# Last 37 scan tiles: g rows by DMA into freed row slots, and a third PSUM bank pair for the decay tiles

A Trainium2 kernel in raw Bass, reviewed for correctness before it was run.

## The reference

~~~python
import numpy as np
import jax
import jax.numpy as jnp
def _softmax(x, axis=-1):
    return jax.nn.softmax(x, axis=axis)
def _gelu(x):
    return jax.nn.gelu(x, approximate=True)
def _silu(x):
    return jax.nn.silu(x)
def _sigmoid(x):
    return jax.nn.sigmoid(x)
def _layernorm(x, axis=-1, eps=1e-05):
    m = jnp.mean(x, axis=axis, keepdims=True)
    v = jnp.var(x, axis=axis, keepdims=True)
    return (x - m) / jnp.sqrt(v + eps)
def _scatter_add(tgt, idx, src, axis=0):
    return tgt.at[idx].add(src)
def _segment_sum(src, seg, n):
    return jax.ops.segment_sum(src, seg, n)
kernel_name = 'mk_prb_d1_jaxref_r8_bf7ebf'
def setup_inputs(seed: int=0):
    np.random.seed(seed)
    _w = jnp.asarray
    def _L0_attn_setup():
        import jax, jax.numpy as jnp
        import numpy as np
        DIM = 256
        STATE = 64
        DT_RANK = 128
        CHUNK = 64
        key = jax.random.key(seed)
        ks = jax.random.split(key, 8)
        B, L, D, N, R = (4, 256, DIM, STATE, DT_RANK)
        x = jax.random.normal(ks[0], (B, L, D), dtype=jnp.float32)
        norm_w = jnp.ones((D,), jnp.float32)
        norm_b = jnp.zeros((D,), jnp.float32)
        x_proj_w = jax.random.normal(ks[1], (R + 2 * N, D), jnp.float32) * (1.0 / np.sqrt(D))
        dt_proj_w = jax.random.normal(ks[2], (D, R), jnp.float32) * (1.0 / np.sqrt(R))
        dt_proj_b = jax.random.normal(ks[3], (D,), jnp.float32) * 0.01
        A_log = jnp.log(jnp.tile(jnp.arange(1, N + 1, dtype=jnp.float32)[None, :], (D, 1)))
        D_param = jnp.ones((D,), jnp.float32)
        out_proj_w = jax.random.normal(ks[4], (D, D), jnp.float32) * (1.0 / np.sqrt(D))
        return {'x': x, 'norm_w': norm_w, 'norm_b': norm_b, 'x_proj_w': x_proj_w, 'dt_proj_w': dt_proj_w, 'dt_proj_b': dt_proj_b, 'A_log': A_log, 'D_param': D_param, 'out_proj_w': out_proj_w}
    _L0_attn_in = _L0_attn_setup()
    def _L0_ffn_setup():
        import jax, jax.numpy as jnp
        import numpy as np
        from jax import lax
        HIDDEN = 256
        N_EXPERTS = 64
        TOP_K = 6
        N_GROUP = 8
        TOPK_GROUP = 4
        MOE_INTER = 128
        SHARED_INTER = 512
        ROUTED_SCALE = 2.5
        def relu2(x):
            r = jax.nn.relu(x)
            return r * r
        def _route(x2d, gate_w, gate_bias):
            T = x2d.shape[0]
            logits = jnp.einsum('th,eh->te', x2d.astype(jnp.float32), gate_w.astype(jnp.float32))
            scores = jax.nn.sigmoid(logits)
            scores_b = scores + gate_bias[None, :]
            grp = scores_b.reshape(T, N_GROUP, N_EXPERTS // N_GROUP)
            grp_score = lax.top_k(grp, 2)[0].sum(axis=-1)
            _, gidx = lax.top_k(grp_score, TOPK_GROUP)
            gmask = jax.nn.one_hot(gidx, N_GROUP, dtype=jnp.float32).sum(axis=1)
            emask = jnp.repeat(gmask, N_EXPERTS // N_GROUP, axis=1)
            masked = jnp.where(emask > 0, scores_b, -jnp.inf)
            _, eidx = lax.top_k(masked, TOP_K)
            w = jnp.take_along_axis(scores, eidx, axis=1)
            w = w / (w.sum(axis=-1, keepdims=True) + 1e-20) * ROUTED_SCALE
            route_w = jnp.zeros((T, N_EXPERTS), jnp.float32).at[jnp.arange(T)[:, None], eidx].set(w)
            return route_w
        key = jax.random.key(seed)
        ks = jax.random.split(key, 7)
        s_h = 1.0 / np.sqrt(HIDDEN)
        s_i = 1.0 / np.sqrt(MOE_INTER)
        s_s = 1.0 / np.sqrt(SHARED_INTER)
        return {'hidden_states': jax.random.normal(ks[0], (2, 64, HIDDEN), jnp.float32), 'gate_w': jax.random.normal(ks[1], (N_EXPERTS, HIDDEN), jnp.float32) * s_h, 'gate_bias': jax.random.normal(ks[2], (N_EXPERTS,), jnp.float32) * 0.1, 'w_up_shared': jax.random.normal(ks[3], (HIDDEN, SHARED_INTER), jnp.float32) * s_h, 'w_down_shared': jax.random.normal(ks[4], (SHARED_INTER, HIDDEN), jnp.float32) * s_s, 'w1_experts': jax.random.normal(ks[5], (N_EXPERTS, HIDDEN, MOE_INTER), jnp.float32) * s_h, 'w2_experts': jax.random.normal(ks[6], (N_EXPERTS, MOE_INTER, HIDDEN), jnp.float32) * s_i}
    _L0_ffn_in = _L0_ffn_setup()
    _d = {'L0_attn_x': _L0_attn_in['x'], 'L0_attn_norm_w': _L0_attn_in['norm_w'], 'L0_attn_norm_b': _L0_attn_in['norm_b'], 'L0_attn_x_proj_w': _L0_attn_in['x_proj_w'], 'L0_attn_dt_proj_w': _L0_attn_in['dt_proj_w'], 'L0_attn_dt_proj_b': _L0_attn_in['dt_proj_b'], 'L0_attn_A_log': _L0_attn_in['A_log'], 'L0_attn_D_param': _L0_attn_in['D_param'], 'L0_attn_out_proj_w': _L0_attn_in['out_proj_w'], 'L0_ffn_gate_w': _L0_ffn_in['gate_w'], 'L0_ffn_gate_bias': _L0_ffn_in['gate_bias'], 'L0_ffn_w_up_shared': _L0_ffn_in['w_up_shared'], 'L0_ffn_w_down_shared': _L0_ffn_in['w_down_shared'], 'L0_ffn_w1_experts': _L0_ffn_in['w1_experts'], 'L0_ffn_w2_experts': _L0_ffn_in['w2_experts']}
    _x0 = _d['L0_attn_x']
    _d['L0_attn_x'] = jax.random.normal(jax.random.fold_in(jax.random.key(seed), 1), (2, 1024, 256), dtype=_x0.dtype)
    del _x0
    return _d
def reference(L0_attn_x, L0_attn_norm_w, L0_attn_norm_b, L0_attn_x_proj_w, L0_attn_dt_proj_w, L0_attn_dt_proj_b, L0_attn_A_log, L0_attn_D_param, L0_attn_out_proj_w, L0_ffn_gate_w, L0_ffn_gate_bias, L0_ffn_w_up_shared, L0_ffn_w_down_shared, L0_ffn_w1_experts, L0_ffn_w2_experts):
    def _L0_attn_ref(x, norm_w, norm_b, x_proj_w, dt_proj_w, dt_proj_b, A_log, D_param, out_proj_w):
        import jax, jax.numpy as jnp
        import numpy as np
        DIM = 256
        STATE = 64
        DT_RANK = 128
        CHUNK = 64
        B, L, D = x.shape
        N = STATE
        mu = jnp.mean(x, axis=-1, keepdims=True)
        var = jnp.var(x, axis=-1, keepdims=True)
        xn = (x - mu) / jnp.sqrt(var + 1e-05) * norm_w + norm_b
        proj = xn @ x_proj_w.T
        R = dt_proj_w.shape[1]
        delta, B_ssm, C_ssm = jnp.split(proj, [R, R + N], axis=-1)
        delta = jax.nn.softplus(delta @ dt_proj_w.T + dt_proj_b)
        A = -jnp.exp(A_log)
        c_idx = jnp.arange(L) % CHUNK
        C_used = C_ssm[:, c_idx, :]
        def step(h, inp):
            dt, b, xt, c = inp
            dA = jnp.exp(dt[:, :, None] * A)
            h = dA * h + dt[:, :, None] * b[:, None, :] * xt[:, :, None]
            y = jnp.einsum('bdn,bn->bd', h, c)
            return (h, y)
        h0 = jnp.zeros((B, D, N), x.dtype)
        xs = (jnp.moveaxis(delta, 1, 0), jnp.moveaxis(B_ssm, 1, 0), jnp.moveaxis(xn, 1, 0), jnp.moveaxis(C_used, 1, 0))
        _, ys = jax.lax.scan(step, h0, xs)
        y = jnp.moveaxis(ys, 0, 1)
        return (y + x * D_param) @ out_proj_w.T
    def _L0_ffn_ref(hidden_states, gate_w, gate_bias, w_up_shared, w_down_shared, w1_experts, w2_experts):
        import jax, jax.numpy as jnp
        import numpy as np
        from jax import lax
        HIDDEN = 256
        N_EXPERTS = 64
        TOP_K = 6
        N_GROUP = 8
        TOPK_GROUP = 4
        MOE_INTER = 128
        SHARED_INTER = 512
        ROUTED_SCALE = 2.5
        def relu2(x):
            r = jax.nn.relu(x)
            return r * r
        def _route(x2d, gate_w, gate_bias):
            T = x2d.shape[0]
            logits = jnp.einsum('th,eh->te', x2d.astype(jnp.float32), gate_w.astype(jnp.float32))
            scores = jax.nn.sigmoid(logits)
            scores_b = scores + gate_bias[None, :]
            grp = scores_b.reshape(T, N_GROUP, N_EXPERTS // N_GROUP)
            grp_score = lax.top_k(grp, 2)[0].sum(axis=-1)
            _, gidx = lax.top_k(grp_score, TOPK_GROUP)
            gmask = jax.nn.one_hot(gidx, N_GROUP, dtype=jnp.float32).sum(axis=1)
            emask = jnp.repeat(gmask, N_EXPERTS // N_GROUP, axis=1)
            masked = jnp.where(emask > 0, scores_b, -jnp.inf)
            _, eidx = lax.top_k(masked, TOP_K)
            w = jnp.take_along_axis(scores, eidx, axis=1)
            w = w / (w.sum(axis=-1, keepdims=True) + 1e-20) * ROUTED_SCALE
            route_w = jnp.zeros((T, N_EXPERTS), jnp.float32).at[jnp.arange(T)[:, None], eidx].set(w)
            return route_w
        orig_shape = hidden_states.shape
        x2d = hidden_states.reshape(-1, HIDDEN)
        shared = jnp.einsum('ti,ih->th', relu2(jnp.einsum('th,hi->ti', x2d, w_up_shared)), w_down_shared)
        route_w = _route(x2d, gate_w, gate_bias)
        h = jnp.einsum('th,ehi->tei', x2d, w1_experts)
        a = relu2(h) * route_w[:, :, None].astype(x2d.dtype)
        routed = jnp.einsum('tei,eih->th', a, w2_experts)
        return (shared + routed).reshape(orig_shape)
    x = L0_attn_x
    xn = _layernorm(x, axis=-1)
    x = x + _L0_attn_ref(xn, L0_attn_norm_w, L0_attn_norm_b, L0_attn_x_proj_w, L0_attn_dt_proj_w, L0_attn_dt_proj_b, L0_attn_A_log, L0_attn_D_param, L0_attn_out_proj_w) + _L0_ffn_ref(xn, L0_ffn_gate_w, L0_ffn_gate_bias, L0_ffn_w_up_shared, L0_ffn_w_down_shared, L0_ffn_w1_experts, L0_ffn_w2_experts)
    return x
_drawn_inputs = setup_inputs
def setup_inputs(seed=0):
    import zlib
    import numpy as np
    out = dict(_drawn_inputs(seed))
    spreads = {'L0_attn_norm_w': (1.0, 0.2), 'L0_attn_norm_b': (0.0, 0.1), 'L0_attn_D_param': (1.0, 0.6)}
    factors = {'L0_attn_dt_proj_b': 8.0}
    for name, (base, spread) in spreads.items():
        noise = np.random.default_rng([zlib.crc32(name.encode()), seed]).standard_normal(out[name].shape)
        drawn = base * np.exp(spread * noise) if base else spread * noise
        out[name] = jnp.asarray(drawn.astype(out[name].dtype))
    for name, factor in factors.items():
        out[name] = (out[name] * factor).astype(out[name].dtype)
    return out
~~~

## The kernel before

This version passed the check below.

Parts that the change does not touch are left out, as marked.

~~~python
import math
import numpy as np
import concourse.bass as bass
from concourse import mybir
from contextlib import ExitStack
P = 128
T = 2048
NBATCH = 2
L = T // NBATCH
D = 256
N = 64
RANK = 128
PERIOD = 64
EXPERTS, TOPK, GROUPS, TOPG = 64, 6, 8, 4
INTER, SHARED = 128, 512
SCALE = 2.5
EPS = 1e-5
BIG = 1e30
TT = T // P
BLK = 8
CH = D // BLK
PAIRS = CH // 2
SL = NBATCH * PAIRS
GRP = 8
PRE = 1
NPRE = 24
LATE = 219
COMB = 2
GATHER0 = 214
PACE, LAG = 2.3, 3
MBUF = 3
NPAIR = 80
SLOTS = (SL * (BLK - 1) - NPRE) // 2
REST = 8
FIRST = 1
AHEAD, PER_SCAN = 48, 2.4
NMT = 2 * NPAIR
NXT = NMT
DLEAD, GLEAD, ULEAD = 2, 4, 3
SUB = 4
NPK = 4
NGS = 4
GSLEAD = 8
YPART = {1: (0, 6), 3: (6, 11), 5: (11, 16)}
YSPREAD = {0: (0, 2), 1: (2, 5), 2: (5, 7), 3: (7, 9), 4: (9, 12), 5: (12, 14), 6: (14, 16)}
assert LATE <= (BLK - 1) * SL + GSLEAD - 1 and NMT >= (T * TOPK + EXPERTS * (P - 1)) // P
PARTS = 3
ROWS = PARTS * 2 * SUB
RING = 18
HALF_TURN = 4 * SL + 21
AGAIN, AGAIN_STEP = 5 * SL + 20, 2
def state_space_and_experts(nc, x, xprojT, dtT, vecs, A_l, outT, gateT, gbias, w_up, w_down, w_exp, out):
    f32, bf16 = mybir.dt.float32, mybir.dt.bfloat16
    i32, u32 = mybir.dt.int32, mybir.dt.uint32
    ALU, ACT, AX = mybir.AluOpType, mybir.ActivationFunctionType, mybir.AxisListType
    ctx = ExitStack()
    with ctx:
        def sb(name, shape, dt=f32):
            return ctx.enter_context(nc.sbuf_tensor(name, shape, dt))
        def sem(name):
            return ctx.enter_context(nc.semaphore(name))
        pk_d = nc.dram_tensor("pk_d", (NBATCH * D // (2 * SUB), P, 512), bf16, kind="Internal").ap()
        xg_d = nc.dram_tensor("xg_d", (NXT * P, D), f32, kind="Internal").ap()
        xs_d = nc.dram_tensor("xs_d", (T, D), f32, kind="Internal").ap()
        yg_d = nc.dram_tensor("yg_d", (NMT * P, D), f32, kind="Internal").ap()
        g_d = nc.dram_tensor("g_d", (D, NBATCH, L), f32, kind="Internal").ap()
        ys_d = nc.dram_tensor("ys_d", (D, NBATCH, L), f32, kind="Internal").ap()
        map_d = nc.dram_tensor("map_d", (2 * P, 1), u32, kind="Internal").ap()
        X = sb("X", [P, TT, D])
        XN = sb("XN", [P, TT, D])
# ... lines 71 to 79 left out
        CB = sb("CB", [P, NBATCH, PERIOD, 32])
        H = sb("H", [P, 2 * GRP, L])
        U = sb("U", [P, 4, L])
        GS = sb("GS", [P, 2, L])
        PK = sb("PK", [P, NPK, 512], bf16)
        sel = sb("sel", [P, SUB, P], bf16)
        YS = sb("YS", [P, 2, P])
        XG = sb("XG", [P, MBUF, 2, D])
        WE = sb("WE", [P, MBUF, 2, 2 * INTER + D])
        W1 = WE[:, :, :, 0:2 * INTER].rearrange("p a u (k i) -> p a u k i", k=2)
        W2 = WE[:, :, :, 2 * INTER:]
        XT = sb("XT", [P, 2, 2, P])
        RL = sb("RL", [P, 2, P])
        AS = sb("AS", [P, 2, P])
        YO = sb("YO", [P, MBUF, 2, D])
        ps = ctx.enter_context(nc.psum_tensor("ps", [P, 8, 512], f32))
# ... lines 96 to 126 left out
        OH = [H[:, 8 + k // 2, k % 2 * 512:(k % 2 + 1) * 512].bitcast(bf16) for k in range(TOPK)]
# ... lines 128 to 227 left out
        s_pk = [sem(f"parts_loaded{n}") for n in range(NPK)]
        s_gs = [sem(f"g_rows_loaded{n}") for n in range(NGS)]
        g_stored = sem("g_stored")
        g_copied = sem("g_copied")
        ga_bcast = sem("ga_bcast")
        s_we = [sem(f"experts_loaded{b}") for b in range(MBUF)]
        sel_ready = sem("sel_ready")
        sel_turned = sem("sel_turned")
        s_ys = [sem(f"y_stored{b}") for b in range(2)]
        s_mx = [sem(f"moe_loaded{b}") for b in range(MBUF)]
        s_mo = [sem(f"moe_stored{b}") for b in range(MBUF)]
        s_y = [sem(f"y_{k}_loaded") for k in ("first_half", "second_half", "last_block", "last_groups")]
        s_g = [sem(f"rows_gathered{b}") for b in range(RING)]
        s_os = [sem(f"out_stored{b}") for b in range(2)]
        def row(n):
            n %= RING
            return WE[:, n // 4, n % 4 // 2, n % 2 * D:(n % 2 + 1) * D] if n < 12 else XG[:, (n - 12) // 2, n % 2, :]
        def at_least_0(value):
            return max(value, 0) if isinstance(value, int) else value
        def vector_tile(i):
            return i < NPRE or i >= LATE or i % 4 == 3
        def on_gpsimd(it, c):
            return not vector_tile(it * SL + c) if isinstance(it, int) else c % 4 != 3
        def by_gpsimd(it, c):
            if isinstance(it, int):
                return sum(not vector_tile(i) for i in range(it * SL + c))
            return (it - PRE) * (SL // 4 * 3) + c // 4 * 3 + min(c % 4, 3)
        def by_vector(it, c):
            if isinstance(it, int):
                return sum(vector_tile(i) for i in range(it * SL + c))
            return NPRE + (it - PRE) * (SL // 4) + c // 4
        def by_dma(it, c):
            if isinstance(it, int):
                return sum(not vector_tile(i) and i % 2 == 0 for i in range(it * SL + c))
            return (it - PRE) * (SL // 2) + (c + 1) // 2
        def by_act(it, c):
            if isinstance(it, int):
                return sum(not vector_tile(i) and i % 4 == 1 for i in range(it * SL + c))
            return (it - PRE) * (SL // 4) + (c + 2) // 4
        def dma_slot(c):
            return c // 2 % NGS
        def act_slot(c):
            return c // 4 % 2
        def g_rows_dma(it, c):
            return on_gpsimd(it, c) and c % 2 == 0
        def g_copy_act(it, c):
            return on_gpsimd(it, c) and c % 4 == 1
        def two_g(it, c):
            return isinstance(it, int) and (it * SL + c < NPRE or it * SL + c >= LATE)
        def half_g(it, c):
            return not two_g(it, c) and not on_gpsimd(it, c)
        def a_tile(c):
            return ps[:, 2 * (c % 2):2 * (c % 2) + 2, :].rearrange("p a c -> p (a c)")
        def copy_step(i, k):
            return {(NPRE + 1, 0): NPRE - 4, (NPRE + 1, 1): NPRE - 3, (NPRE + 5, 0): NPRE - 2}.get((i, k), i - 8 + 2 * k)
        def copies(it, s):
            n = it * SL + s if isinstance(it, int) else 3 * SL + s
            return [(k, i - n + s) for i in range(n, n + 10) for k in range(2)
                    if NPRE <= i < LATE and i % 4 == 1 and copy_step(i, k) == n]
        def spread_out(it):
            return it == 0 or it == BLK - 1
        def scatters_until(i):
            return min(AHEAD + math.ceil(PER_SCAN * (i + 1)), TT * TOPK)
        def gathers_until(i):
            beside = min(max(i + 1 - GATHER0, 0), LATE - 4 - GATHER0)
            return min(beside + math.ceil(PACE * max(i + 5 - LATE, 0)), TT * TOPK)
        ROWS_UNTIL = [0] * (GATHER0 + LAG)
        while ROWS_UNTIL[-1] < TT * TOPK:
            ROWS_UNTIL.append(min(gathers_until(len(ROWS_UNTIL) - LAG), ROWS_UNTIL[-1] // TOPK * TOPK + TOPK))
        def rows_until(i):
            return ROWS_UNTIL[min(max(i, 0), len(ROWS_UNTIL) - 1)]
        def beyond(it, c):
            return isinstance(it, int) and it * SL + c >= BLK * SL
        PAIR_SLOT = [n for n in range(FIRST, SLOTS - 2) if (n - FIRST) % REST != REST - 1][:NPAIR]
# ... lines 302 to 316 left out
        JOBS = ([("xnT", q, "act") for q in range(6)] + [("logit", 0, "act")]
# ... lines 318 to 322 left out
        JN = {(k, q): n for n, (k, q, _) in enumerate(JOBS)}
        BANKS = ([0, 1, 2, 3, 4, 5, 6, 7, 0, 1] + [2, 3, 4, 5, 6, 7, 0, 1] + [2, 3, 4, 5] + [6, 7, 0, 1]
# ... lines 325 to 330 left out
        SH_FIRST, SH_LAST = 4, 24
# ... lines 332 to 336 left out
        def _(sp):
# ... lines 338 to 361 left out
            def load_rates(block_no, b):
                sp.dma_start(Acur[:, b, :], Aneg[:, bass.ds(block_no * PAIRS, PAIRS)]).then_inc(s_acur[b], 16)
            def load_sub(block_no, q):
                sub = q // (PAIRS // SUB) * (D // (2 * SUB)) + q % (PAIRS // SUB)
                sp.dma_start(PK[:, q % NPK, :],
                             pk_d[bass.ds(block_no * (PAIRS // SUB) + sub, 1)].rearrange("s (c r) t -> (s r) c t", r=16))\
                    .then_inc(s_pk[q % NPK], 16)
            def load_g(block_no, c):
                b, pair = c // PAIRS % NBATCH, c % PAIRS
                two_rows = g_d[bass.ds(block_no * CH + 2 * pair, 2), b, :]
                sp.dma_start(gslot[dma_slot(c)], two_rows.unsqueeze(0).broadcast_to((N, 2, L)))\
                    .then_inc(s_gs[dma_slot(c)], 16)
            def store_parts(q, kind, split, first, second):
                h, b = q // 2, q % 2
                sp.wait_ge(first, q + 1)
                sp.wait_ge(second, q + 1)
                sp.wait_ge(split, q + 1)
                for a in range(PARTS):
                    src = prt[q % 2][:, kind, :] if a == 2 else prt3[q % 2][:, 2 * kind + a, :]
                    dst = pk_d.rearrange("s (c k f a) t -> (s c) k f a t", k=2, f=2, a=4)
                    c0 = b * D + h * P
                    sp.dma_start(dst[c0:c0 + P, kind, :, a], src.rearrange("p (f t) -> p f t", f=2))\
                        .then_inc(parts_stored, 16)
            def store_g(q):
                h, b = q // 2, q % 2
                sp.wait_ge(g_done, q + 1)
                sp.dma_start(g_d[h * P:(h + 1) * P, b, :], l_t[q % 2]).then_inc(g_stored, 16)
            sp.wait_ge(aneg_ready, 2)
            load_rates(0, 0)
# ... lines 391 to 435 left out
            def body(it, moe):
                for s in range(SL):
# ... lines 438 to 445 left out
                    if it * SL + s == NPRE + 2 * FIRST - 4:
                        sp.wait_ge(scattered, 16 * TT * TOPK)
                        for p in range(MBUF):
                            load_inputs(p)
                            load_weights(experts_of(p), p)
                    if s % PAIRS == 0:
                        if not beyond(it, s + PAIRS):
                            sp.wait_ge(scan_done, it * SL + s)
                            load_rates(it + s // PAIRS, 1 - s // PAIRS)
                    if s % SUB == 0:
                        q = s // SUB + NPK - 1
                        if not beyond(it, q * SUB):
                            sp.wait_ge(dt_bcast, it * SL + (q - NPK + 1) * SUB + 1)
                            load_sub(it + q // (SL // SUB), q % (SL // SUB))
                    c = s + GSLEAD
                    if not beyond(it, c) and g_rows_dma(it, c):
                        n = by_gpsimd(it, c - 2 * NGS)
                        sp.wait_ge(xs_stored, 16)
                        if not isinstance(n, int) or it * SL + c - 2 * NGS >= NPRE:
                            sp.wait_ge(u_pool, n + 3)
                        load_g(it + c // SL, c % SL)
                    if s % GRP == GRP - 1:
                        F = it * 4 + s // GRP - 1
                        if not (isinstance(F, int) and F < 0):
                            ps_, pblk = ((s - GRP), it) if s >= GRP else (s - GRP + SL, it - 1)
                            store_group(F, pblk, ps_)
                    if it == BLK - 1 and s == 2 * GRP - 1:
                        sp.wait_ge(u_pool, by_gpsimd(BLK, 0) + 2)
                        for par in range(2):
                            sp.wait_ge(s_ys[par], 32 * ((BLK - 1) * 2))
                        sp.dma_start(yT[0:P - CH, 1, :, :], ys_d[P:D - CH, :, :]).then_inc(s_y[1], 16)
                    if it * SL + s == HALF_TURN - 6:
                        for par in range(2):
                            sp.wait_ge(s_ys[par], 32 * BLK)
                        sp.dma_start(yA, ys_d[0:P, :, :]).then_inc(s_y[0], 16)
                    if it == BLK - 1 and s == 26:
                        for par in range(2):
                            sp.wait_ge(s_ys[par], 32 * (BLK * 2 - 1))
                        sp.dma_start(yT[P - CH:, 1, 0, :], ys_d[D - CH:D, 0, :]).then_inc(s_y[2], 16)
                    if moe and s % 2 == 1:
                        n = (it * SL + s - NPRE) // 2
                        done, taken = pair_in(n - 2), pair_in(n)
                        if done is not None and done + MBUF < NPAIR:
                            es = experts_of(done + MBUF)
                            sp.wait_ge(moe_L2, done + 2)
                            load_weights(es, done + MBUF)
                        if taken is not None and taken + MBUF < NPAIR:
                            sp.wait_ge(moe_T, taken + 1)
                            load_inputs(taken + MBUF)
# ... lines 495 to 503 left out
            sp.wait_ge(s_ys[0], 32 * (BLK * 2))
            sp.dma_start(yT[P - CH:P - CH // 2, 1, 1, :], ys_d[D - CH:D - CH // 2, 1, :]).then_inc(s_y[3], 16)
            store_group(BLK * 4 - 1, BLK - 1, SL - GRP)
            sp.wait_ge(s_ys[1], 32 * (BLK * 2))
            sp.dma_start(yT[P - CH // 2:, 1, 1, :], ys_d[D - CH // 2:D, 1, :]).then_inc(s_y[3], 16)
            for k in range(TT):
                sp.wait_ge(out_ready, k + 1)
# ... lines 511 to 513 left out
            for par in range(MBUF):
                sp.wait_ge(s_mo[par], 16 + 16 * len(range(par, NPAIR, MBUF)))
                sp.wait_ge(s_mx[par], 16 * len(range(par, NPAIR, MBUF)))
                sp.wait_ge(s_we[par], 32 * len(range(par, NPAIR, MBUF)))
        @block.gpsimd
        def _(pool):
# ... lines 520 to 527 left out
            nc.gpsimd.memset(onesb, 1.0).then_inc(consts, 1)
            nc.gpsimd.memset(YS[:, 0, 0:1], 0.0).then_inc(u_pool, 2)
            nc.gpsimd.memset(YS[:, 0, 1:2], 0.0).then_inc(moe_L2, 1)
            nc.gpsimd.memset(YS[:, 0, 2:3], 0.0).then_inc(moe_out, 2)
# ... lines 532 to 559 left out
            def body(it):
                for s in range(SL):
                    c = s + GLEAD
                    if not beyond(it, c) and on_gpsimd(it, c):
# ... lines 564 to 566 left out
                        else:
                            pool.wait_ge(g_copied, 2 * by_act(it, c) + 2)
                        pool.wait_ge(scan_done, it * SL + c - 3)
                        b = c // PAIRS % NBATCH
                        nc.gpsimd.tensor_tensor(U[:, c % 4, :], rows, B2[:, b * L:(b + 1) * L],
                                                ALU.mult).then_inc(u_pool, 1)
                    if it <= PRE:
                        i = it * SL + s
                        due = range(scatters_until(i - 1), scatters_until(i))
                        if len(due):
                            pool.wait_ge(scan_done, i + 1)
                        for n in due:
                            scatter(n)
                    i = it * SL + s
                    if i == GATHER0:
                        for par in range(MBUF):
                            pool.wait_ge(s_mo[par], 16 + 16 * len(range(par, NPAIR, MBUF)))
                    due = range(gathers_until(i - 1), gathers_until(i))
                    if len(due):
                        pool.wait_ge(scan_done, i + 1)
                    for n in due:
                        gather(n)
# ... lines 589 to 595 left out
            def weight(k):
                pool.wait_ge(oh_ready, k + 1)
                if k >= 3:
                    pool.wait_ge(wn_summed, k - 2)
                nc.gpsimd.tensor_tensor(weighted[k % 3], OH[k], sc, ALU.mult).then_inc(oh_sc, 1)
            for k in range(TOPK):
                weight(k)
# ... lines 603 to 613 left out
        def _(act):
# ... lines 615 to 621 left out
            def turned_xn2(q):
# ... lines 623 to 625 left out
                nc.scalar.activation(xn2T[:, h, 512 * g4:512 * g4 + 512], ps[:, job_bank(JN["xn2T", q]), :], ACT.Identity,
                                     bias=vec[:, h, 1:2], scale=vec[:, h, 0:1]).then_inc(act_evac, 1)
            def exp_of_logits(q):
                n = JN["logit", q]
# ... lines 630 to 643 left out
            act.wait_ge(w_in, 80)
            nc.scalar.activation(Aneg[:, 0:P], Aneg[:, 0:P], ACT.Exp).then_inc(a_exp, 1)
            normed_again(0)
            for g4 in range(1, 4):
# ... lines 648 to 652 left out
            for q in range(4):
                n = JN["dpre", q]
                act.wait_ge(job_done, n + 1)
                nc.scalar.copy(dpre[:, 512 * q:512 * q + 512], ps[:, job_bank(n), :]).then_inc(act_evac, 1)
            def dt_before_softplus(q):
                h = q // 2
# ... lines 659 to 676 left out
            def exp_of(q):
                act.wait_ge(z_ready, q + 1)
                nc.scalar.activation(e_t[q], e_t[q], ACT.Exp, scale=-1.0).then_inc(exp_ready, 1)
            def first_part(q, kind):
                act.wait_ge(g_done if kind else dt_done, q + 1)
# ... lines 682 to 695 left out
            for q in range(4):
                n = JN["B", q]
                act.wait_ge(job_done, n + 1)
                nc.scalar.copy(B2[:, 512 * q:512 * q + 512], ps[:, job_bank(n), :]).then_inc(act_evac, 1)
            act.wait_ge(sel_ready, 4 * PARTS)
            nc.scalar.copy(sel[:, :, :].rearrange("p j (n h) -> p j h n", h=2),
                           sel_by_half.rearrange("p j (h n) -> p j h n", h=2)).then_inc(sel_turned, 1)
            act.wait_ge(wend_in, 16)
            for h in range(2):
                nc.scalar.activation(dwo[:, h, :], wo[:, h, :], ACT.Copy, scale=vec[:, h, 3:4]).then_inc(dwo_ready, 1)
            def shared_steps(first, last):
                for s in range(first, last):
# ... lines 708 to 720 left out
            for q in range(4):
                n = JN["prefix", q]
                act.wait_ge(job_done, n + 1)
                dst = pos if q < 2 else tot
                nc.scalar.copy(dst[:, 512 * (q % 2):512 * (q % 2) + 512], ps[:, job_bank(n), :]).then_inc(act_evac, 1)
            shared_steps(SH_FIRST, 12)
            log_of_one_plus(0)
# ... lines 728 to 753 left out
            first_part(3, 1)
            shared_steps(22, 23)
            second_part(2, 0)
            second_part(3, 0)
            shared_steps(23, SH_LAST)
            second_part(2, 1)
            second_part(3, 1)
            def decay(it, c):
                b, pair = c // PAIRS % NBATCH, c % PAIRS
                if pair == 0:
                    act.wait_ge(s_acur[b], (it + c // SL + 1) * 16)
                act.wait_ge(dt_bcast, it * SL + c + 1)
                nc.scalar.activation(a_tile(c), a_tile(c), ACT.Exp, scale=Acur[:, b, pair:pair + 1]).then_inc(a_ready, 1)
            def turn(h, b, first, last):
                yv = (yT[:, h, b, :] if h else yA[:, b, :]).rearrange("p (r c) -> p c r", r=PERIOD)[:, first:last, :]
                zv = xnT[:, h, b * L:(b + 1) * L].rearrange("p (c r) -> p c r", r=PERIOD)[:, first:last, :]
                nc.scalar.copy(zv, yv).then_inc(y_turned, 1)
            def scale_ident(m):
                t, k = m // TOPK, m % TOPK
                if m == 0:
                    act.wait_ge(consts, 1)
                    act.wait_ge(slots_ready, TOPK)
                if m == 8:
                    act.wait_ge(s_mo[0], 16 + 16 * len(range(0, NPAIR, MBUF)))
                if t >= 2:
                    act.wait_ge(rows_summed, t - 1)
                nc.scalar.activation(scaled[m % len(scaled)], ident[:, :], ACT.Copy, scale=wn[:, t, k:k + 1])\
                    .then_inc(scaled_ident, 1)
            def keep_sum(t):
                act.wait_ge(rows_summed, t + 1)
                nc.scalar.copy(XN[:, t, :], sums(t)).then_inc(comb, 1)
            def evac_group(F, par):
                if isinstance(F, int) and F < 0:
                    return
                act.wait_ge(y_filled, F + 1)
                act.wait_ge(s_ys[par], at_least_0((F - par) * 16))
                nc.scalar.copy(YS[:, par, :], ps[:, 7, 0:P]).then_inc(y_evac, 1)
            def body(it, moe):
                for s in range(SL):
                    if rows_summed_in(it * SL + s) is not None:
                        keep_sum(rows_summed_in(it * SL + s))
                    if not beyond(it, s + DLEAD):
                        decay(it, s + DLEAD)
                    if it == 0 and s % 2 == 1 and SH_LAST + s // 2 < 2 * TT:
                        shared_steps(SH_LAST + s // 2, SH_LAST + s // 2 + 1)
                    i = s // 2
                    n = (it * SL + s - NPRE) // 2
                    done, middle, taken = ((pair_in(n - k) if moe and s % 2 == 0 else None) for k in (2, 1, 0))
                    if done is not None:
                        outputs(done)
                    if middle is not None:
                        m = middle + 1
                        act.wait_ge(moe_L1, m)
                        nc.scalar.activation(RL[:, :, :], ps[:, 4, 0:2 * P].rearrange("p (u t) -> p u t", u=2), ACT.Relu)\
                            .then_inc(moe_relu, 1)
                        act.wait_ge(moe_relu, m)
                        act.wait_ge(moe_L2, m)
                        nc.scalar.activation(AS[:, :, :], RL[:, :, :], ACT.Square).then_inc(moe_sq, 1)
                    if taken is not None:
                        act.wait_ge(moe_T, taken + 1)
                        nc.scalar.copy(XT[:, :, :, :].rearrange("p u k t -> p (u k t)"), ps[:, 6, :]).then_inc(moe_xT, 1)
                    for k, c in copies(it, s):
                        act.wait_ge(ga_bcast, 2 * by_act(it, c) + k + 1)
                        if k == 0 and not (isinstance(it, int) and it * SL + c - 8 < NPRE):
                            act.wait_ge(u_pool, by_gpsimd(it, c - 8) + 3)
                        nc.scalar.copy(GS[:, act_slot(c), 512 * k:512 * k + 512], ps[:, 5, :]).then_inc(g_copied, 1)
                    n = it * SL + s - HALF_TURN
                    if 0 <= n < 16 and n % 2 == 0:
# ... lines 822 to 834 left out
            def outputs(p):
                act.wait_ge(moe_L2, p + 2)
                act.wait_ge(s_mo[p % MBUF], p // MBUF * 16 + 16)
                nc.scalar.copy(YO[:, p % MBUF, :, :].rearrange("p u d -> p (u d)"), ps[:, 6, :]).then_inc(moe_out, 1)
            for c in range(DLEAD):
                decay(0, c)
# ... lines 841 to 855 left out
        def _(dve):
# ... lines 857 to 861 left out
            V = nc.vector
# ... lines 863 to 873 left out
            link(V.tensor_tensor(nwt[:, 0, :], nwt[:, 0, :], mv[:, :, 1], ALU.mult))
            V.tensor_scalar(rtmp[:, 1, :], nwt[:, 0, :], EPS, None, ALU.add).then_inc(stats_ready, 1)
            dve.wait_ge(sqrt_ready, 1)
            link(V.reciprocal(rstd[:, :, :], rstd[:, :, :]))
# ... lines 878 to 881 left out
            for k in range(TT):
                V.tensor_scalar(XN[:, k, :], X[:, k, :], mv[:, k, 0:1], rstd[:, 0, k:k + 1],
                                ALU.subtract, ALU.mult).then_inc(xn_ready, 1)
            def steps_of_two(h):
                two = (2 * h, 2 * h + 1)
# ... lines 887 to 894 left out
                for q in two:
                    b = q % 2
                    dve.wait_ge(ln_ready, q + 1)
                    link(V.tensor_tensor(l_t[b], l_t[b], u_t[b], ALU.subtract))
                    V.scalar_tensor_tensor(z_t[q], z_t[q], 0.0, l_t[b], ALU.max, ALU.add).then_inc(dt_done, 1)
                    dve.wait_ge(dt_done, q + 1)
                for q in two:
                    b = q % 2
                    V.tensor_tensor(l_t[b], z_t[q], xn2T[:, h, b * L:(b + 1) * L], ALU.mult).then_inc(g_done, 1)
                for q in two:
                    if q >= 2:
# ... lines 906 to 931 left out
            dve.wait_ge(a_exp, 1)
            V.tensor_scalar(Aneg[:, 0:P], Aneg[:, 0:P], -1.0, None, ALU.mult).then_inc(aneg_ready, 1)
            V.memset(Aneg[:, P:], 0.0).then_inc(aneg_ready, 1)
            bc8 = lambda a: a.unsqueeze(2).broadcast_to((P, P, 8))
# ... lines 936 to 971 left out
            for k in range(TOPK):
                dve.wait_ge(oh_sc, k + 1)
                V.tensor_reduce(wn[:, :, k], t64(weighted[k % 3]), AX.X, ALU.add).then_inc(wn_summed, 1)
            dve.wait_ge(wn_summed, TOPK)
            wsum = small[:, 640:656]
# ... lines 977 to 998 left out
            link(V.tensor_scalar(nt, nt, float(P), None, ALU.mult))
            V.tensor_tensor(t64(pos), t64(pos), nt.unsqueeze(1).broadcast_to((P, TT, EXPERTS)), ALU.add).then_inc(pos_ready, 1)
            for c in range(2):
                link(V.tensor_scalar(one, incl, pid[:, c:c + 1], None, ALU.is_le))
# ... lines 1003 to 1015 left out
            for b in range(2):
                n = JN["C", b]
                dve.wait_ge(job_done, n + 1)
                cv = CB[:, b, :, :].rearrange("p (j i) m -> p j (i m)", j=4)
                cp = ps[:, job_bank(n), 0:PERIOD].rearrange("p (j i) -> p j i", j=4)
                V.tensor_scalar(cv[:, :, 0:511:34], cp, parity[:, 0:1], None, ALU.mult)
                V.tensor_scalar(cv[:, :, 1:512:34], cp, parity[:, 1:2], None, ALU.mult).then_inc(dve_evac, 1)
            dve.wait_ge(slots_ready, TOPK)
            steps_of_two(0)
            steps_of_two(1)
            dve.wait_ge(split_g, 4)
            def product(it, c, k):
                b = c // PAIRS % NBATCH
                if two_g(it, c):
                    dve.wait_ge(g_bcast, 2 * by_vector(it, c) + 2)
                    V.tensor_tensor(U[:, c % 4, :].rearrange("p (a c) -> p a c", a=2), ps[:, 4:6, :],
                                    B2[:, b * L:(b + 1) * L].rearrange("p (a c) -> p a c", a=2), ALU.mult)\
                        .then_inc(g_used, 2)
                else:
                    dve.wait_ge(g_bcast, 2 * by_vector(it, c) + k + 1)
                    V.tensor_tensor(U[:, c % 4, 512 * k:512 * k + 512], ps[:, 4, :],
                                    B2[:, b * L + 512 * k:b * L + 512 * k + 512], ALU.mult).then_inc(g_used, 1)
            def scan(it, s):
                i = it * SL + s
                if i == 4:
                    dve.wait_ge(first_t, 4)
                if i == GRP - 1:
                    dve.wait_ge(parts_stored, 16 * 24)
                    dve.wait_ge(g_stored, 16 * 4)
                if s % GRP == 0:
                    dve.wait_ge(y_filled, at_least_0(it * 4 + s // GRP - 1))
                if on_gpsimd(it, s):
                    dve.wait_ge(u_pool, by_gpsimd(it, s) + 3)
                else:
                    dve.wait_ge(g_used, 2 * by_vector(it, s) + 2)
                dve.wait_ge(a_ready, i + 1)
                V.tensor_tensor_scan(H[:, (s // GRP % 2) * GRP + s % GRP, :],
                                     a_tile(s), U[:, s % 4, :], 0.0, ALU.mult, ALU.add).then_inc(scan_done, 1)
            def body(it, moe):
                for s in range(SL):
                    scan(it, s)
                    if not beyond(it, s + 1) and half_g(it, s + 1):
                        product(it, s + 1, 1)
                    if not beyond(it, s + ULEAD) and not on_gpsimd(it, s + ULEAD):
                        product(it, s + ULEAD, 0)
            for c in range(ULEAD):
                product(0, c, 0)
            dve.wait_ge(first_t, 3)
            for it in range(PRE):
                body(it, True)
# ... lines 1066 to 1074 left out
        def _(pe):
            mm = nc.tensor.matmul
            def shared_step(s):
# ... lines 1078 to 1084 left out
                elif i < 2:
                    pe.wait_ge(sh_copied, at_least_0(4 * q - 2 + i + 1))
                elif i < 6:
                    pe.wait_ge(up_sq, 4 * q + i - 1)
# ... lines 1089 to 1167 left out
            def y_rows(F, s, first, last):
# ... lines 1169 to 1171 left out
                if first == 0:
                    pe.wait_ge(scan_done, (F + 1) * GRP)
                    pe.wait_ge(y_evac, F)
                for i in range(first, last):
                    for j in range(4):
                        o = ps[32 * j:32 * j + 32, 7, 0:P].rearrange("p (g c) -> p g c", g=GRP)
                        ins = mm(o, CB[:, b, 16 * j + i, :], hb[:, :, :, 16 * j + i], start=(i == 0), stop=(i == 15))
                if last == 16:
                    ins.then_inc(y_filled, 1)
            def parts_for(it, c):
                q = c // SUB
                pe.wait_ge(s_pk[q % NPK], (it * (SL // SUB // NPK) + q // NPK + 1) * 16)
            def spread(g, c, bank):
                return mm(ps[:, bank, :], sel[32 * g:32 * g + ROWS, c % SUB, :],
                          PK[32 * g:32 * g + ROWS, c // SUB % NPK, :], start=True, stop=True)
            def bcast_dt(it, c):
                parts_for(it, c)
                pe.wait_ge(scan_done, at_least_0(it * SL + c - 1))
                spread(0, c, 2 * (c % 2))
                spread(1, c, 2 * (c % 2) + 1).then_inc(dt_bcast, 1)
            def bcast_g(it, c, k):
                v = by_vector(it, c)
                parts_for(it, c)
                if two_g(it, c):
                    pe.wait_ge(g_used, 2 * v)
                    if it * SL + c >= LATE:
                        pe.wait_ge(moe_relu, NPAIR)
                        pe.wait_ge(g_copied, 2 * by_act(BLK, 0))
                    spread(2, c, 4)
                    spread(3, c, 5).then_inc(g_bcast, 2)
                else:
                    pe.wait_ge(g_used, 2 * v + k)
                    spread(2 + k, c, 4).then_inc(g_bcast, 1)
            def bcast_ga(it, c, k):
                a = by_act(it, c)
                parts_for(it, c)
                if isinstance(it, int) and it * SL + c == NPRE + 1:
                    pe.wait_ge(g_used, 2 * NPRE)
                if k or not isinstance(a, int) or a:
                    pe.wait_ge(g_copied, 2 * a + k)
                spread(2 + k, c, 5).then_inc(ga_bcast, 1)
            def body(it, moe):
                for s in range(SL):
                    i = s // 2
                    n = (it * SL + s - NPRE) // 2
                    done, middle, taken = ((pair_in(n - k) if moe and s % 2 == 0 else None) for k in (2, 1, 0))
                    if not beyond(it, s + DLEAD):
                        bcast_dt(it, s + DLEAD)
                    for k, c in ((1, s + 2), (0, s + GLEAD)):
                        if not beyond(it, c) and half_g(it, c):
                            if moe and pairs_until(n - 1):
                                pe.wait_ge(moe_relu, pairs_until(n - 1))
                            elif isinstance(it, int) and it == BLK - 1:
                                pe.wait_ge(moe_relu, NPAIR)
                            bcast_g(it, c, k)
                    if s % 2 == 1:
                        for k, c in copies(it, s):
                            bcast_ga(it, c, k)
                    if done is not None:
                        second_layer(done, pairs_until(n - 1))
                    if middle is not None:
                        c = s + 3 - s % 4
                        pe.wait_ge(g_used, 2 * by_vector(it, c) + 1 + s % 4 // 2)
                        pe.wait_ge(moe_xT, middle + 1)
                        pe.wait_ge(s_we[middle % MBUF], middle // MBUF * 32 + 32)
# ... lines 1237 to 1248 left out
                    F = it * 4 + s // GRP - 1
# ... lines 1250 to 1261 left out
            def add_row(t, k):
                n = t * TOPK + k
                if n == 0:
                    pe.wait_ge(moe_out, NPAIR + 2)
                    pe.wait_ge(x_again, 16 * TT)
                    pe.wait_ge(y_turned, 8)
# ... lines 1268 to 1293 left out
            def project(t):
                mm(ps[:, t % 7, 0:D], xnT[:, 1, t * P:(t + 1) * P], wo[:, 1, :], start=True, stop=True).then_inc(fin_mm, 1)
            y_rows(BLK * 4 - 1, SL - GRP, 0, 16)
            pe.wait_ge(scan_done, BLK * SL)
            pe.wait_ge(g_used, 2 * by_vector(BLK, 0))
            pe.wait_ge(g_copied, 2 * by_act(BLK, 0))
            pe.wait_ge(moe_out, NPAIR + 2)
            pe.wait_ge(y_turned, 10)
            for t in range(6):
# ... lines 1303 to 1307 left out
            for t in range(6, TT // 2):
                pe.wait_ge(out_ready, at_least_0(t - 6))
                project(t)
            for t in range(TT // 2, TT):
# ... lines 1312 to 1314 left out
def kernel(**inputs):
# ... lines 1316 to 1338 left out
    args = [nc.dram_tensor(k, v.shape, mybir.dt.from_np(v.dtype), kind="ExternalInput").ap() for k, v in arrays.items()]
    args.append(nc.dram_tensor("out_dram", (T, D), mybir.dt.float32, kind="ExternalOutput").ap())
# ... lines 1341 to 1344 left out
~~~

## The change

For tiles from `LATE` = 219 on, the g rows are no longer spread by the tensor engine into PSUM banks 4 and 5. The sync engine loads them straight from `g_d`, six steps ahead, into row slots that GpSimd and ScalarE have finished with. Banks 4 and 5 then become a third pair for the decay tiles from `THREE` = 218, so the dt spread and its exponential run three tiles ahead of the scan instead of two. This should keep the vector engine fed through the tail, where it does every product as well as every scan.

~~~diff
--- before.py
+++ after.py
@@ -24,8 +24,9 @@
 GRP = 8
 PRE = 1
 NPRE = 24
 LATE = 219
+THREE = 218
 COMB = 2
 GATHER0 = 214
 PACE, LAG = 2.3, 3
 MBUF = 3
@@ -36,8 +37,9 @@
 AHEAD, PER_SCAN = 48, 2.4
 NMT = 2 * NPAIR
 NXT = NMT
 DLEAD, GLEAD, ULEAD = 2, 4, 3
+TLEAD = 6
 SUB = 4
 NPK = 4
 NGS = 4
 GSLEAD = 8
@@ -236,8 +238,9 @@
         s_ys = [sem(f"y_stored{b}") for b in range(2)]
         s_mx = [sem(f"moe_loaded{b}") for b in range(MBUF)]
         s_mo = [sem(f"moe_stored{b}") for b in range(MBUF)]
         s_y = [sem(f"y_{k}_loaded") for k in ("first_half", "second_half", "last_block", "last_groups")]
+        s_tail = [sem(f"last_g_rows_loaded{n}") for n in range(6)]
         s_g = [sem(f"rows_gathered{b}") for b in range(RING)]
         s_os = [sem(f"out_stored{b}") for b in range(2)]
         def row(n):
             n %= RING
@@ -272,13 +275,23 @@
             return on_gpsimd(it, c) and c % 2 == 0
         def g_copy_act(it, c):
             return on_gpsimd(it, c) and c % 4 == 1
         def two_g(it, c):
-            return isinstance(it, int) and (it * SL + c < NPRE or it * SL + c >= LATE)
+            return it * SL + c < NPRE
+        def tail_g(it, c):
+            return it * SL + c >= LATE
+        def tail_slot(i):
+            return (0, 1)[i - LATE] if i < LATE + 2 else 2 + (i - LATE - 2) % 4
+        TAIL_ROWS = [gslot[2], gslot[3], GS[:, 1, :], GS[:, 0, :], gslot[0], gslot[1]]
+        def dt_tiles(i):
+            return [c for c, due in ((i + DLEAD, i + DLEAD < THREE), (i + DLEAD + 1, i + DLEAD + 1 >= THREE))
+                    if due and c < BLK * SL]
         def half_g(it, c):
-            return not two_g(it, c) and not on_gpsimd(it, c)
-        def a_tile(c):
-            return ps[:, 2 * (c % 2):2 * (c % 2) + 2, :].rearrange("p a c -> p (a c)")
+            return not two_g(it, c) and not on_gpsimd(it, c) and not tail_g(it, c)
+        def a_pair(i):
+            return 2 * (i % 3) if i >= THREE else 2 * (i % 2)
+        def a_tile(i):
+            return ps[:, a_pair(i):a_pair(i) + 2, :].rearrange("p a c -> p (a c)")
         def copy_step(i, k):
             return {(NPRE + 1, 0): NPRE - 4, (NPRE + 1, 1): NPRE - 3, (NPRE + 5, 0): NPRE - 2}.get((i, k), i - 8 + 2 * k)
         def copies(it, s):
             n = it * SL + s if isinstance(it, int) else 3 * SL + s
@@ -370,8 +383,17 @@
                 b, pair = c // PAIRS % NBATCH, c % PAIRS
                 two_rows = g_d[bass.ds(block_no * CH + 2 * pair, 2), b, :]
                 sp.dma_start(gslot[dma_slot(c)], two_rows.unsqueeze(0).broadcast_to((N, 2, L)))\
                     .then_inc(s_gs[dma_slot(c)], 16)
+            def load_tail_g(i):
+                b, pair, n = i // PAIRS % NBATCH, i % PAIRS, tail_slot(i)
+                first_use = {LATE: 212, LATE + 1: 214, LATE + 2: 213, LATE + 3: 217, LATE + 4: 216, LATE + 5: 218}
+                if i in first_use:
+                    sp.wait_ge(u_pool, by_gpsimd(0, first_use[i]) + 3)
+                else:
+                    sp.wait_ge(g_used, 2 * by_vector(0, i - 4) + 2)
+                two_rows = g_d[i // SL * CH + 2 * pair:i // SL * CH + 2 * pair + 2, b, :]
+                sp.dma_start(TAIL_ROWS[n], two_rows.unsqueeze(0).broadcast_to((N, 2, L))).then_inc(s_tail[n], 16)
             def store_parts(q, kind, split, first, second):
                 h, b = q // 2, q % 2
                 sp.wait_ge(first, q + 1)
                 sp.wait_ge(second, q + 1)
@@ -463,15 +485,18 @@
                         sp.wait_ge(xs_stored, 16)
                         if not isinstance(n, int) or it * SL + c - 2 * NGS >= NPRE:
                             sp.wait_ge(u_pool, n + 3)
                         load_g(it + c // SL, c % SL)
+                    if LATE <= it * SL + s + TLEAD < BLK * SL:
+                        load_tail_g(it * SL + s + TLEAD)
                     if s % GRP == GRP - 1:
                         F = it * 4 + s // GRP - 1
                         if not (isinstance(F, int) and F < 0):
                             ps_, pblk = ((s - GRP), it) if s >= GRP else (s - GRP + SL, it - 1)
                             store_group(F, pblk, ps_)
                     if it == BLK - 1 and s == 2 * GRP - 1:
                         sp.wait_ge(u_pool, by_gpsimd(BLK, 0) + 2)
+                        sp.wait_ge(g_used, 2 * by_vector(0, LATE + 2))
                         for par in range(2):
                             sp.wait_ge(s_ys[par], 32 * ((BLK - 1) * 2))
                         sp.dma_start(yT[0:P - CH, 1, :, :], ys_d[P:D - CH, :, :]).then_inc(s_y[1], 16)
                     if it * SL + s == HALF_TURN - 6:
@@ -762,9 +787,10 @@
                 b, pair = c // PAIRS % NBATCH, c % PAIRS
                 if pair == 0:
                     act.wait_ge(s_acur[b], (it + c // SL + 1) * 16)
                 act.wait_ge(dt_bcast, it * SL + c + 1)
-                nc.scalar.activation(a_tile(c), a_tile(c), ACT.Exp, scale=Acur[:, b, pair:pair + 1]).then_inc(a_ready, 1)
+                a = a_tile(it * SL + c)
+                nc.scalar.activation(a, a, ACT.Exp, scale=Acur[:, b, pair:pair + 1]).then_inc(a_ready, 1)
             def turn(h, b, first, last):
                 yv = (yT[:, h, b, :] if h else yA[:, b, :]).rearrange("p (r c) -> p c r", r=PERIOD)[:, first:last, :]
                 zv = xnT[:, h, b * L:(b + 1) * L].rearrange("p (c r) -> p c r", r=PERIOD)[:, first:last, :]
                 nc.scalar.copy(zv, yv).then_inc(y_turned, 1)
@@ -791,10 +817,10 @@
             def body(it, moe):
                 for s in range(SL):
                     if rows_summed_in(it * SL + s) is not None:
                         keep_sum(rows_summed_in(it * SL + s))
-                    if not beyond(it, s + DLEAD):
-                        decay(it, s + DLEAD)
+                    for c in dt_tiles(it * SL + s):
+                        decay(c // SL, c % SL)
                     if it == 0 and s % 2 == 1 and SH_LAST + s // 2 < 2 * TT:
                         shared_steps(SH_LAST + s // 2, SH_LAST + s // 2 + 1)
                     i = s // 2
                     n = (it * SL + s - NPRE) // 2
@@ -1030,8 +1056,12 @@
                     dve.wait_ge(g_bcast, 2 * by_vector(it, c) + 2)
                     V.tensor_tensor(U[:, c % 4, :].rearrange("p (a c) -> p a c", a=2), ps[:, 4:6, :],
                                     B2[:, b * L:(b + 1) * L].rearrange("p (a c) -> p a c", a=2), ALU.mult)\
                         .then_inc(g_used, 2)
+                elif tail_g(it, c):
+                    n = tail_slot(it * SL + c)
+                    dve.wait_ge(s_tail[n], 16 if n < 2 else 16 * ((it * SL + c - LATE - 2) // 4 + 1))
+                    V.tensor_tensor(U[:, c % 4, :], TAIL_ROWS[n], B2[:, b * L:(b + 1) * L], ALU.mult).then_inc(g_used, 2)
                 else:
                     dve.wait_ge(g_bcast, 2 * by_vector(it, c) + k + 1)
                     V.tensor_tensor(U[:, c % 4, 512 * k:512 * k + 512], ps[:, 4, :],
                                     B2[:, b * L + 512 * k:b * L + 512 * k + 512], ALU.mult).then_inc(g_used, 1)
@@ -1049,9 +1079,9 @@
                 else:
                     dve.wait_ge(g_used, 2 * by_vector(it, s) + 2)
                 dve.wait_ge(a_ready, i + 1)
                 V.tensor_tensor_scan(H[:, (s // GRP % 2) * GRP + s % GRP, :],
-                                     a_tile(s), U[:, s % 4, :], 0.0, ALU.mult, ALU.add).then_inc(scan_done, 1)
+                                     a_tile(i), U[:, s % 4, :], 0.0, ALU.mult, ALU.add).then_inc(scan_done, 1)
             def body(it, moe):
                 for s in range(SL):
                     scan(it, s)
                     if not beyond(it, s + 1) and half_g(it, s + 1):
@@ -1185,19 +1215,21 @@
                 return mm(ps[:, bank, :], sel[32 * g:32 * g + ROWS, c % SUB, :],
                           PK[32 * g:32 * g + ROWS, c // SUB % NPK, :], start=True, stop=True)
             def bcast_dt(it, c):
                 parts_for(it, c)
-                pe.wait_ge(scan_done, at_least_0(it * SL + c - 1))
-                spread(0, c, 2 * (c % 2))
-                spread(1, c, 2 * (c % 2) + 1).then_inc(dt_bcast, 1)
+                i = it * SL + c
+                pe.wait_ge(scan_done, at_least_0(i - 2 if i >= THREE else i - 1))
+                if i == THREE:
+                    pe.wait_ge(moe_relu, NPAIR)
+                    pe.wait_ge(g_used, 2 * by_vector(0, LATE))
+                    pe.wait_ge(g_copied, 2 * by_act(0, LATE))
+                spread(0, c, a_pair(i))
+                spread(1, c, a_pair(i) + 1).then_inc(dt_bcast, 1)
             def bcast_g(it, c, k):
                 v = by_vector(it, c)
                 parts_for(it, c)
                 if two_g(it, c):
                     pe.wait_ge(g_used, 2 * v)
-                    if it * SL + c >= LATE:
-                        pe.wait_ge(moe_relu, NPAIR)
-                        pe.wait_ge(g_copied, 2 * by_act(BLK, 0))
                     spread(2, c, 4)
                     spread(3, c, 5).then_inc(g_bcast, 2)
                 else:
                     pe.wait_ge(g_used, 2 * v + k)
@@ -1214,10 +1246,10 @@
                 for s in range(SL):
                     i = s // 2
                     n = (it * SL + s - NPRE) // 2
                     done, middle, taken = ((pair_in(n - k) if moe and s % 2 == 0 else None) for k in (2, 1, 0))
-                    if not beyond(it, s + DLEAD):
-                        bcast_dt(it, s + DLEAD)
+                    for c in dt_tiles(it * SL + s):
+                        bcast_dt(c // SL, c % SL)
                     for k, c in ((1, s + 2), (0, s + GLEAD)):
                         if not beyond(it, c) and half_g(it, c):
                             if moe and pairs_until(n - 1):
                                 pe.wait_ge(moe_relu, pairs_until(n - 1))
~~~

## The check

The check is the build for the chip, then a run in the instruction-level simulator with its race detector on. The run must end, and the outputs must be finite and agree with the reference within bounds. The ways it can end:

A. it passes
B. a data race: two accesses to the same memory (SBUF, PSUM or DRAM) that nothing orders, a PSUM bank conflict among them
C. a semaphore race: a wait that different increments can meet, or an increment or clear that is not ordered with a wait and can change what the wait sees
D. deadlock or hang: instructions wait on each other for ever, whether the build finds the cycle, the simulator stops, or the run times out
E. NaN or inf turns up in an output or on the way
F. wrong values: finite, but they differ from the reference by more than the check allows
G. a read of memory that was never written or still holds another tile's data, or an access out of bounds
H. the build refuses the kernel: no space, an operand or instruction that the hardware rules do not allow, or a check of the builder such as low-precision accumulation
I. the chip stops the program with an error

## The review, before the run

**PSUM pairs, the riskiest part.** Before 218 a tile uses pair `2 * (i % 2)`: 216 is in banks 0-1 and 217 in 2-3. From 218 it is `2 * (i % 3)`: 218 in 4-5, 219 in 0-1, 220 in 2-3, 221 in 4-5.
- Each tile from 219 on reuses the pair of tile i-3. The wait `scan_done >= i - 2` means scan i-3 has finished, and this also holds across the change of mapping.
- Tile 218 takes over banks 4-5. Their last readers are the Relu on bank 4, the half products of tile 215 on bank 4, and the copies of tile 217 out of bank 5. The waits `moe_relu, NPAIR`, `g_used, 2 * by_vector(0, LATE)` and `g_copied, 2 * by_act(0, LATE)` cover all three.
- Those waits cannot hang at PE step 215. The 80th pair sits in slot 91, so its first layer is at step 208. The halves of tile 215 are spread at steps 211 and 213, and those of tile 217 at 209 and 211.

**Tile order.** `dt_tiles(215)` gives [217, 218], 214 gives [216], 216 gives [219], 252 gives [255], and later steps give nothing. PE and ACT use the same list, so `dt_bcast` and `a_ready` stay one per tile and in order. `decay(c // SL, c % SL)` and `parts_for` compute the same `s_acur` and `s_pk` thresholds as before.

**Row slots.** The last owners by `dma_slot` and `act_slot` are:
- gslot[2]: 212; gslot[3]: 214; gslot[0]: 216; gslot[1]: 218.
- GS slot 1: 213; GS slot 0: 217.

This matches `first_use` against `TAIL_ROWS`. `u_pool` starts at 2, so `by_gpsimd + 3` is exactly that tile's product. From 225 on, `g_used >= 2 * by_vector(0, i - 4) + 2` is the product of the slot's previous tile. Both halves of 215 are counted by DVE step 214, before 219 at step 216, so the count is not ambiguous.

**s_tail.** Slots 0 and 1 load once and wait for 16. Slots 2 to 5 wait for `16 * ((i - 221) // 4 + 1)`. A slot's next load is issued only after its previous value was consumed, so two loads never share a semaphore in flight.

**U.** The product of tile c runs at DVE step c-3, after scan c-4 on the same engine. GpSimd's last write is tile 218, and scan 218 waits for it.

**PK.** `load_sub` at step i replaces the group i-4..i-1 after `dt_bcast >= i + 1`. The last g spread from group 212..215 is at PE step 213, before `bcast_dt(216)` at step 214. Tail tiles read PK only for dt.

**Reuse by yT.** The load of `yT[0:P - CH, 1, :, :]` at step 239 now also waits for the products of 219 and 220, the only tail users of gslot[2] and gslot[3]. The other two gslots and GS stay in use to 255, which is sound only if nothing writes them earlier. The aliases are not shown, but y for h = 0 comes from `yA`, which fits.

**Progress.** SP step 213 needs GpSimd step 208, and step 218 needs GpSimd step 214, where the product precedes the `GATHER0` wait. From step 219 SP waits on DVE step i-1, while DVE needs that load only at step i+3. Group stores on SP wait for evacuations that do not depend on those later loads.

**Numbers and shapes.** `load_tail_g` uses the same rows and the same (N, 2, L) broadcast as `load_g`. The fp32 rows replace a sum of bf16 parts, so accuracy does not fall.

**Build.** `two_g` drops its `isinstance` guard, and `dt_tiles` and `tail_g` compare `it` directly. GpSimd and ACT already need an integer (`gathers_until(i)`, `0 <= n < 16`), so the bodies appear to be unrolled. Six more semaphores look affordable.

**Least trusted.** The unseen aliases of gslot and GS during the tail come first. Next are the omitted PE lines that issue the two-bank g spread, which must be conditioned on `two_g`.

A 85%, B 6%, C 1%, D 3%, E 0.5%, F 1.5%, G 0.5%, H 2%, I 0.5%
Forecast: A

## The result

The version failed with a data race.

~~~text
RaceCondition: Single-core race (core 0)
WRITE(U) without proper synchronization with prior op READ(U) which is DVE instruction #559, but this WRITE is only synchronized with DVE instructions through #558.
Prior Instruction I-8219 : DVE TensorScalarPtr wait:S[a_ready]>=216 out=[dt.float32@H_set+7168:[[16384, 128], [1, 1024]]] in=[dt.float32@ps_set+1024:[[4096, 128], [1, 1024]], 0, dt.float32@U_set+3072:[[4096, 128], [1, 1024]]] op0=AluOpType.mult reverse0=False op1=AluOpType.add reverse1=False apply_transpose=False is_tensor_scalar_addr=False is_scalar_tensor_tensor=True is_tensor_tensor_scan=True negate_second_output=False  update:S[scan_done]++1
Current Instruction I-8225 : DVE TensorTensor out=[dt.float32@U_set+3072:[[4096, 128], [1, 1024]]] in=[dt.float32@X_set+2048:[[4096, 128], [1, 1024]], dt.float32@B2_set+1024:[[2048, 128], [1, 1024]]] op=AluOpType.mult  update:S[g_used]+=2
~~~

## The repair

A later version passed the same check. Against the failing version:

~~~diff
--- before.py
+++ after.py
@@ -1054,18 +1054,19 @@
                 b = c // PAIRS % NBATCH
                 if two_g(it, c):
                     dve.wait_ge(g_bcast, 2 * by_vector(it, c) + 2)
                     V.tensor_tensor(U[:, c % 4, :].rearrange("p (a c) -> p a c", a=2), ps[:, 4:6, :],
                                     B2[:, b * L:(b + 1) * L].rearrange("p (a c) -> p a c", a=2), ALU.mult)\
                         .then_inc(g_used, 2)
                 elif tail_g(it, c):
                     n = tail_slot(it * SL + c)
                     dve.wait_ge(s_tail[n], 16 if n < 2 else 16 * ((it * SL + c - LATE - 2) // 4 + 1))
+                    dve.wait_ge(scan_done, it * SL + c - 3)
                     V.tensor_tensor(U[:, c % 4, :], TAIL_ROWS[n], B2[:, b * L:(b + 1) * L], ALU.mult).then_inc(g_used, 2)
                 else:
                     dve.wait_ge(g_bcast, 2 * by_vector(it, c) + k + 1)
                     V.tensor_tensor(U[:, c % 4, 512 * k:512 * k + 512], ps[:, 4, :],
                                     B2[:, b * L + 512 * k:b * L + 512 * k + 512], ALU.mult).then_inc(g_used, 1)
             def scan(it, s):
                 i = it * SL + s
                 if i == 4:
                     dve.wait_ge(first_t, 4)
~~~

## Why

**Which tiles.** With 32 tiles per trip, the prior instruction waits for `a_ready` 216, so it is the scan of tile 215. Its H offset 7168 is slot 7 (step 23 of trip 6), and U+3072 is slot 215 % 4 = 3. The current instruction writes the same U slot and reads B2+1024, the second batch. It adds 2 to `g_used`, as a tail product does. That fits tile 219, the first tail tile: 219 % 4 = 3, and step 27 belongs to b = 1. The race is a write after a read on one engine: product 219 overwrites the values that scan 215 reads.

**Order in the code.** DVE runs scan 215, then scan 216, then product 219 (`product(it, s + ULEAD, 0)` at step 216). The checker does not accept that program order. It wants a semaphore showing that scan 215 has finished, and none of the waits up to the product does:

- Scan 215 waits for `g_used` of its own second half product, which DVE issued at step 214.
- Scan 216 waits for `a_ready` 217. That follows `bcast_dt` of tile 216, which waited for `scan_done` 215, so it proves scans up to 214.
- Scan 216 also waits for `u_pool` of tile 216, whose GpSimd product waited for `scan_done` 213. It starts a group, so it waits for `y_filled` 26 too, the group of tiles 200 to 207, whose `y_rows` waits for `scan_done` 208.
- Product 219 waits for `s_tail[0]`. SP issued that load after `u_pool` showed GpSimd's product of tile 212, which itself waited for `scan_done` 209. SP had also waited for `dt_bcast` 213 at step 212, which leads to `scan_done` 211.

The furthest of these is the second half product of 215, the last compute instruction in DVE code before scan 215. This agrees with "only synchronized with DVE instructions through #558", with scan 215 as #559; the numbering itself is not shown.

**What the change removed.** For a half tile the order came through the tensor engine. At PE step s, `bcast_dt(s + 2)` waits for `scan_done` s + 1, meaning scan s. `bcast_g(s + 4, 0)` follows it in PE order, so `g_bcast` tells DVE that the U slot of tile s is free. The GpSimd products state the same condition directly: `pool.wait_ge(scan_done, it * SL + c - 3)`. The old tail also waited for `g_bcast`, and that version passed. The PE lines issuing its two-bank spread are left out, so the exact chain there is inferred.

The new branch replaces `g_bcast` with `s_tail`. That semaphore orders the row data and the row slot, but says nothing recent about scans.

**More than one tile.** By the same count, product 220 lacks scan 216: scan 217's `a_ready` proves only scan 215. From tile 218 on, `bcast_dt` waits for `i - 2`, so `a_ready` proves even less. From tile 225 on, `load_tail_g` waits for products, not scans. The tool stopped at the first conflict, so no report covers the others.

**The repair.** It is one added line: `dve.wait_ge(scan_done, it * SL + c - 3)`. For c = 219 this is 216, which scan 215's own update completes. For each tail tile c it proves scan c-4, the last reader of slot c % 4. It is a real completion wait, so it cures the missing order and does not merely hide it. It cannot hang, since scan c-4 stands before product c on the same engine.

The PSUM pairs, `dt_tiles`, `load_tail_g`, the `s_tail` counts and the `yT` wait are untouched by the repair and passed with it. None of them needed a change.

## On a chip

Nothing shown settles that a chip would go wrong. The Trainium skill's page "VectorE: DVE Perf Modes" reports stale reads between consecutive Vector instructions with no semaphore, and says one intervening Vector op removes them. Here the hazard is a write after a read with scan 216 in between, so harm looks unlikely, but the page did not measure this case.

## The review in hindsight

The step that went wrong is the line on U: "The product of tile c runs at DVE step c-3, after scan c-4 on the same engine." It took program order on DVE as enough and moved on without looking for a semaphore. The tile arithmetic was right; only the ordering evidence was missing.

The printed code argued against that assumption. DVE waits on its own increments elsewhere: `dve.wait_ge(dt_done, q + 1)` after DVE's own `dt_done`, and the scan's `g_used` wait on DVE's own product. GpSimd's products guard their own slots of `U` with `scan_done` at `c - 3`. Asking which wait carries `scan_done` c-3 into the new `tail_g` branch finds none in the printed lines: `s_tail[0]` leads back to 211 and `a_ready` to 215, against the 216 needed.

The review gave B 6%, but tied its distrust to unseen aliases and omitted PE lines. Its checks of banks, tile order, row slots and `s_tail` counts agree with the repaired version passing with those lines unchanged.

## What to carry to other kernels

When a change replaces the semaphore an instruction waits on, list everything the old wait proved, including what it carried from another engine's earlier waits. A wait for new input data does not show that the output buffer is free, unless it also carries proof that the buffer's last reader has finished. In this run the race detector reported a buffer reused on the same engine without a completion wait, so program order alone should not close that question. Compare sibling paths that write the same buffer: a wait one of them states openly must be found, or be provably implied, in the new one.
